# A change to a kernel

A Trainium2 kernel in raw Bass. Each change is traced through the code before it is run; then its result is given, and at the end why.

## The inputs

From the reference program:

~~~python
kernel_name = 'mk_seq_postln_d1_jaxref_r4_5f08f1'
~~~

The reference program's inputs, by name, type and shape:

~~~text
L0_attn_x: float32 [2, 2048, 256]
L0_attn_w_in: float32 [256, 1288]
L0_attn_conv_w: float32 [768, 4]
L0_attn_conv_b: float32 [768]
L0_attn_dt_bias: float32 [8]
L0_attn_a_log: float32 [8]
L0_attn_d_skip: float32 [8]
L0_attn_norm_w: float32 [512]
L0_attn_w_out: float32 [512, 256]
L0_attn_w_fc: float32 [256, 1024]
L0_attn_w_proj: float32 [1024, 256]
L0_ffn_w1_w: float32 [1024, 256]
L0_ffn_w1_s: float32 [1024]
L0_ffn_w2_w: float32 [1024, 256]
L0_ffn_w2_s: float32 [1024]
L0_ffn_h1_w: float32 [1024, 1024]
L0_ffn_h1_s: float32 [1024]
L0_ffn_h2_w: float32 [1024, 1024]
L0_ffn_h2_s: float32 [1024]
L0_ffn_w3_w: float32 [256, 1024]
L0_ffn_w3_s: float32 [256]
~~~

## The kernel

This version passes the check below. Parts that the changes do not touch are left out, as marked.

~~~python
from contextlib import ExitStack
import concourse.bass as bass
from concourse import mybir
F32 = mybir.dt.float32
F32R = mybir.dt.float32r
I32 = mybir.dt.int32
BF16 = mybir.dt.bfloat16
ALU = mybir.AluOpType
ACT = mybir.ActivationFunctionType
AX = mybir.AxisListType
P = 128
TILE = 512
CH = TILE // P
D = 256
KD = D // P
INNER = 512
KI = INNER // P
HEADS = 8
HDIM = INNER // HEADS
CONV = INNER + 2 * P
MC = CONV // P
TAPS = 4
HALO = TAPS - 1
PROJ = 2 * INNER + 2 * P + HEADS
HID = 4 * D
KH = HID // P
# ... lines 27 to 31 left out
CONV_ORDER = (4, 0, 1, 2, 3, 5)
# ... lines 33 to 53 left out
HEAD = orders([f"xbc{m}" for m in CONV_ORDER] + [f"z{c}" for c in range(CH)], ["dtv"])
FIRST = orders(act_items(False, True), dve_items(True))
# ... lines 56 to 58 left out
ACT_BANKS, DVE_BANKS = 2, 3
# ... lines 60 to 66 left out
class Where:
# ... lines 68 to 71 left out
    def act(self, name):
        return self.base[0] + self.orders[0].index(name)
    def dve(self, name):
        return self.base[1] + self.orders[1].index(name)
    def hi(self, name):
# ... lines 77 to 81 left out
def ge(eng, s, value):
    if not (isinstance(value, int) and value <= 0):
        eng.wait_ge(s, value)
def post_ln_block(nc, x, x_t, w_in, conv_w, conv_b, dt_bias, a_log, d_skip, norm_w, w_out, w_fc, w_proj,
                  w_ffn, s1, s2, sh1, sh2, s3, out, seq_len):
    N = x.shape[0]
    TILES = N // TILE
    SEQ_TILES = seq_len // TILE
    PIECE = FFN_WORDS // TILES
    HALVES = 2
    PART = PIECE // HALVES
    LOW = PIECE // CHECKS
    assert PIECE * TILES == FFN_WORDS and LOW * CHECKS == PIECE and CHECKS == 2 * HALVES
    w_head, w_first = Where(HEAD, 0, ()), Where(FIRST, 0, (HEAD,))
# ... lines 96 to 99 left out
    with ctx:
        def sb(name, shape, dt=F32, into=ctx):
            return into.enter_context(nc.sbuf_tensor(name, shape, dt))
        def sem(name):
            return ctx.enter_context(nc.semaphore(name))
        class Steps:
            def __init__(self, eng, s, base):
                self.eng, self.s, self.base, self.n = eng, s, base, 0
            def mark(self, ins):
                self.n += 1
                ins.then_inc(self.s, 1)
                return self.n
            def wait(self, n):
                self.eng.wait_ge(self.s, self.base + n)
            def link(self, ins):
                self.wait(self.mark(ins))
        def layer_norm_stats(step, src, bn, mv, eps):
# ... lines 117 to 125 left out
            step.link(ts(mv[:, 1, :], mv[:, 1, :], 1.0 / D, eps, ALU.mult, ALU.add))
            return nc.vector.scalar_tensor_tensor(out=mv[:, 1, :], in0=mv[:, 2, :], scalar=0.25,
                                                  in1=mv[:, 1, :], op0=ALU.mult, op1=ALU.add)
        STAT_STEPS = CH + 6
        rows = lambda ap, at: (ap.rearrange("n f -> (n f)")[bass.ds(at, TILE * D)]
                               .rearrange("(c p f) -> p c f", p=P, f=D))
        banks = [ctx.enter_context(nc.psum_tensor(f"bank{i}", [P, 512], F32)) for i in range(8)]
        raw = nc.dram_tensor("ffn_raw", (P, FFN_WORDS), F32, kind="Internal").ap()
        rs_dram = nc.dram_tensor("x_rstd_row", (1, TILE), F32, kind="Internal").ap()
        x1_dram = nc.dram_tensor("x1_rows", (N, D), F32, kind="Internal").ap()
        ident, ones = sb("ident", [P, P]), sb("ones", [P, P])
        eps = sb("eps", [P, 4])
        lowsum = sb("lowsum", [P, TILES * CHECKS])
        w_in_hi, w_in_lo = sb("w_in_hi", [P, KD, PROJ], F32R), sb("w_in_lo", [P, KD, PROJ], F32R)
        w1_sb, w2_sb = (w[:].rearrange("p k n -> p (k n)")[:, 0:KD * HID].rearrange("p (k n) -> p k n", k=KD)
                        for w in (w_in_hi, w_in_lo))
        x_in = sb("x_in", [P, CH, D])
# ... lines 143 to 148 stand in the diff
        s_wlo = sem("weight_lo_ready")
        s_nega = sem("neg_a_ready")
# ... lines 151 to 154 left out
        def load_ffn(sp, name, dst, s):
            at, k, n = FFN_COLS[name]
            sp.dma_start(dst[:].bitcast(F32), raw[:, at:at + k * n].rearrange("p (k n) -> p k n", k=k)).then_inc(s, 16)
        a_ctx = ctx.enter_context(ExitStack())
        A = lambda name, shape, dt=F32: sb(name, shape, dt, a_ctx)
# ... lines 160 to 166 left out
        w_fc_hi, w_fc_lo = A("w_fc_hi", [P, KD, HID], F32R), A("w_fc_lo", [P, KD, HID], F32R)
        w_pj_hi, w_pj_lo = A("w_pj_hi", [P, KH, D], F32R), A("w_pj_lo", [P, KH, D], F32R)
        conv_w_sb, conv_b_sb = A("conv_w_sb", [P, MC, TAPS]), A("conv_b_sb", [P, MC])
        dt_bias_b, neg_a, dskip_b = A("dt_bias_b", [P, HEADS]), A("neg_a", [P, HEADS]), A("dskip_b", [P, HEADS])
        norm_w_sb, a_log_b = A("norm_w_sb", [P, KI]), A("a_log_b", [P, HEADS])
        x_res = A("x_res", [P, CH, D])
        junk = A("junk", [P, INNER])
        xT = A("xT", [P, KD, TILE])
        x_rstd = A("x_rstd", [P, TILE])
        xnT_hi, xnT_lo = A("xnT_hi", [P, KD, TILE], F32R), A("xnT_lo", [P, KD, TILE], F32R)
        xp = A("xp", [P, MC, HALO + TILE])
        xc = A("xc", [P, MC, TILE])
        z_s = A("z_s", [P, CH, INNER])
        w_dt = A("w_dt", [P, KD, 2 * HEADS], F32R)
# ... lines 181 to 186 left out
        ssx, lnx, rsx, ssy, lny, rsy, ssh, lnh, r2h = (stat[:, i, :] for i in range(9))
        bn, mv, rsv = A("bn", [P, CH, 6]), A("mv", [P, 3, CH]), A("rsv", [P, CH])
        cum_l, cum_s = A("cum_l", [P, P], F32R), A("cum_s", [P, P], F32R)
        to_l, from_s = A("to_l", [P, HEADS, P], F32R), A("from_s", [P, CH, P], F32R)
        E = A("E", [P, 2, HEADS, P])
        GB = A("GB", [P, 2, 2 * P])
        xt, u, ud, y = (A(n, [P, 2, INNER]) for n in ("xt", "u", "ud", "y"))
        S = A("S", [P, 2, INNER])
        tmp = A("tmp", [P, INNER])
# ... lines 196 to 205 stand in the diff
        xh = chk_xh[:, PART:].rearrange("p (c n) -> p c n", c=CH)
        st_bank = banks[5]
# ... lines 208 to 215 stand in the diff
        s_xT = sem("xT_loaded")
        s_rsx = sem("x_rstd_ready")
        s_rsd = sem("x_rstd_stored")
        s_rsl = sem("x_rstd_spread")
        s_xn = sem("xn_ready")
        s_xnh = sem("xn_hi_ready")
        s_xnl = sem("xn_lo_ready")
# ... lines 223 to 227 left out
        s_ad = sem("act_item_drained")
# ... lines 229 to 236 left out
        s_wdt = sem("dt_weights_ready")
        s_cv = sem("conv_ready")
        s_xc = sem("xc_ready")
        s_halo = sem("halo_kept")
        s_start = sem("halo_and_state_cleared")
# ... lines 242 to 271 left out
        s_ds = sem("dve_step")
# ... lines 273 to 275 left out
        with nc.Block() as block:
            @block.sync
            def _(sp):
                def load_x(t, at):
                    ge(sp, s_rsx, t)
                    src = x.rearrange("n f -> (n f)")[bass.ds(at, TILE * D)].rearrange("(p c f) -> p c f", c=CH, f=D)
                    sp.dma_start(x_in[:], src).then_inc(s_x, 16)
                def load_xT(t, at):
                    ge(sp, s_xnl, t)
                    sp.dma_start(xT[:], x_t[:, bass.ds(at, TILE)].rearrange("(k p) n -> p k n", p=P)).then_inc(s_xT, 16)
                def spread_rstd(t):
# ... lines 287 to 293 stand in the diff
                    ge(sp, s_xh, t)
                    sp.dma_start(x_res[:], rows(x, at)).then_inc(s_xres, 16)
                def load_half(n, at):
                    ge(sp, s_sum, 2 * n)
                    sp.dma_start(chk, w_ffn[:, bass.ds(at, PART)]).then_inc(s_chk, 16)
                def copy_piece(at):
                    sp.dma_start(raw[:, bass.ds(at, PIECE)], w_ffn[:, bass.ds(at, PIECE)]).then_inc(s_raw, 16)
                def store_x1(t, at):
# ... lines 302 to 324 stand in the diff
                load_x(2, 2 * TILE * D)
                load_half(2, 2 * PART)
                def tile(i, at, at_x, at_xT, at_out, piece, half, next_half):
                    load_residual(i, at)
                    if at_xT is not None:
# ... lines 330 to 357 left out
                sp.wait_ge(s_rsx, TILES)
# ... lines 359 to 362 left out
            def _(pe):
# ... lines 364 to 375 left out
                def xbc(w, m):
                    b = act_item(w, f"xbc{m}")
                    cols = slice(INNER + m * P, INNER + (m + 1) * P)
                    for k in range(KD):
                        last = three(b[:], w_in_hi[:, k, cols], w_in_lo[:, k, cols],
                                     xnT_hi[:, k, :], xnT_lo[:, k, :], k == 0, k == KD - 1)
                    last.then_inc(s_ai, 1)
# ... lines 383 to 414 left out
                def exponents(w, i, c, n):
# ... lines 416 to 418 left out
                    src = to_l[:, n * 4:n * 4 + 4, :].rearrange("p h l -> p (h l)")
                    pe.matmul(b[:], from_s[:, c, :], src, start=True, stop=True).then_inc(s_di, 1)
                def sums(t):
                    pe.wait_ge(s_a, t + 1)
                    pe.wait_ge(s_sup, CH * t + 1)
                    pe.matmul(st_bank[:, 0:P], a4[:].rearrange("p r n -> p (r n)"), tri_mid[:], start=True, stop=True)
                    for n, tri in enumerate((tri_le, tri_gt)):
                        last = pe.matmul(st_bank[:, P + n * CH * HEADS:P + (n + 1) * CH * HEADS], tri[:], a, start=True,
                                         stop=True)
                    last.then_inc(s_cum, 1)
# ... lines 429 to 485 left out
                def iteration(w, i, mlp, more):
# ... lines 487 to 512 left out
                    if mlp:
                        fc(w, 5)
                    turn_x(w, i, 2)
                    if mlp:
                        proj(i - 1, 4)
# ... lines 518 to 523 stand in the diff
                        proj(i - 1, 5)
                    turn_y(w, i, 1)
# ... lines 526 to 528 left out
                    if mlp:
# ... lines 530 to 559 left out
                    if more:
                        sums(i + 1)
                        z_rows(w, 2)
                    turn_h(w, 0)
# ... lines 564 to 584 stand in the diff
                iteration(w_last, TILES - 1, True, False)
                proj(TILES - 1, 0)
# ... lines 587 to 592 left out
            def _(act):
                LOG_EXP = "natural_log_exp_and_others"
                act.sem_inc(s_ad, ACT_BANKS)
# ... lines 596 to 598 left out
                    act.wait_ge(s_ai, w.act(name) + 1)
                    return banks[w.act_bank(name)]
# ... lines 601 to 613 stand in the diff
                    nc.scalar.activation(flat3(xnT_hi), flat3(xT), ACT.Copy).then_inc(s_xnh, 1)
                def xbc(w, t, m):
                    b = item(w, f"xbc{m}")
                    if m == CONV_ORDER[0]:
                        ge(act, s_halo, t)
                    nc.scalar.activation(xp[:, m, HALO:], b[:], ACT.Copy)
                    nc.scalar.activation(xc[:, m, :], b[:], ACT.Copy,
                                         scale=conv_w_sb[:, m, TAPS - 1:TAPS]).then_inc(s_ad, 1)
                def softplus(step, w):
                    act.wait_ge(s_dd, w.dve("dtv") + 1 + DVE_BANKS)
                    step.link(nc.scalar.activation(ab_dt, v_dt, ACT.Abs))
                    step.link(nc.scalar.activation(e_dt, ab_dt, ACT.Exp, scale=-1.0))
                    nc.scalar.activation(ln_dt, e_dt, ACT.Ln, bias=eps[:, 2:3]).then_inc(s_dtl, 1)
                def z_silu(w, t, c):
                    b = item(w, f"z{c}")
                    if c == 0:
                        ge(act, s_y, CH * t)
                    nc.scalar.activation(z_s[:, c, :], b[:], ACT.Silu).then_inc(s_ad, 1)
                def conv_silu(t, n):
                    m = CONV_ORDER[n]
                    act.wait_ge(s_cv, MC * t + n + 1)
                    nc.scalar.activation(xc[:, m, :], xc[:, m, :], ACT.Silu,
                                         bias=conv_b_sb[:, m:m + 1]).then_inc(s_xc, 1)
                def rows(w, i, c):
                    b = item(w, f"xt{c}")
                    if c >= 2:
                        act.wait_ge(s_skip, CH * i + c - 1)
                    nc.scalar.activation(xt[:, c % 2, :], b[:], ACT.Copy).then_inc(s_ad, 1)
                def scores(w, i, c):
# ... lines 643 to 646 left out
                    nc.scalar.activation(GB[:, c % 2, :], b[:, 0:2 * P], ACT.Copy).then_inc(s_ad, 1)
# ... lines 648 to 669 left out
                def low_sum(i, n):
                    act.wait_ge(s_low, CHECKS * i + n + 1)
                    part = chk[:, n % HALVES * LOW:(n % HALVES + 1) * LOW]
                    nc.scalar.activation(part, part.bitcast(I32), ACT.Copy,
                                         accum_out=lowsum[:, bass.ds(CHECKS * i + n, 1)]).then_inc(s_sum, 1)
                def hT(w):
# ... lines 676 to 686 left out
                def fc(w, t, j):
# ... lines 688 to 690 left out
                    nc.scalar.activation(m_fc[:, j % 2, :], b[:], ACT.Relu).then_inc(s_ad, 1)
                def fc_square(w, t, j):
                    m = m_fc[:, j % 2, :]
                    act.wait_ge(s_ad, w.act(f"fc{j}") + 1 + ACT_BANKS)
                    nc.scalar.activation(m, m, ACT.Square).then_inc(s_m, 1)
                    if j >= MB:
# ... lines 697 to 702 stand in the diff
                    step = Steps(act, s_as, X_STEPS + DT_STEPS + per * i)
                    rows(w, i, 0)
                    if mlp:
                        fc_square(before, i - 1, 2)
                    scores(w, i, 0)
# ... lines 708 to 713 stand in the diff
                        x_rms(step, i + 1)
                    low_sum(i, 0)
                    if mlp:
                        fc(w, i - 1, 3)
                    rows(w, i, 1)
                    if mlp:
# ... lines 720 to 725 stand in the diff
                    low_sum(i, 1)
                    yT(w, 0)
                    if mlp:
                        fc(w, i - 1, 5)
                    rows(w, i, 2)
                    if mlp:
# ... lines 732 to 737 stand in the diff
                    if mlp:
                        fc(w, i - 1, 6)
                        fc_square(w, i - 1, 6)
                    yT(w, 1)
                    if mlp:
# ... lines 743 to 767 left out
                    if more:
                        z_silu(w, i + 1, 0)
                        conv_silu(i + 1, 0)
                        z_silu(w, i + 1, 1)
# ... lines 772 to 783 stand in the diff
                        conv_silu(i + 1, 4)
                    fc_square(w, i, 1)
                    fc(w, i, 2)
                    if more:
                        conv_silu(i + 1, 5)
                    assert step.n == (per if more else C_STEPS), step.n
# ... lines 790 to 820 stand in the diff
                with act.Fori(2, TILES - 1) as i:
                    iteration(w_loop(i), i, w_loop(i - 1), True)
# ... lines 823 to 829 left out
            def _(pool):
                pool.memset(ident[:], 0.0).then_inc(s_masks, 1)
                pool.memset(ones[:], 1.0).then_inc(s_masks, 1)
# ... lines 833 to 840 left out
                pool.affine_select(out=tri_gt[:], in_=ones[:], compare_op=ALU.is_gt, fill=0.0, base=0,
                                   pattern=[[-1, P]], channel_multiplier=1).then_inc(s_masks, 1)
                pool.affine_select(out=half, in_=ones[:], compare_op=ALU.is_ge, fill=0.0, base=P // 2 - 1,
                                   pattern=[[0, P]], channel_multiplier=-1).then_inc(s_masks, 1)
                pool.memset(rsv[:], 0.0).then_inc(s_masks, 1)
# ... lines 846 to 863 stand in the diff
                        to_l[:], cum_l[:].bitcast(F32).unsqueeze(1).broadcast_to([P, HEADS, P]),
                        own_head[:].unsqueeze(2).broadcast_to([P, HEADS, P]), ALU.mult).then_inc(s_dop, 1)
                    nc.gpsimd.tensor_tensor(
                        from_s[:], cum_s[:].bitcast(F32).unsqueeze(1).broadcast_to([P, CH, P]),
                        own_chunk[:].unsqueeze(2).broadcast_to([P, CH, P]), ALU.mult).then_inc(s_dop, 1)
# ... lines 869 to 872 left out
                def m_lo_part(t, j):
                    pool.wait_ge(s_mh, KH * t + j + 1)
                    nc.gpsimd.tensor_tensor(m_lo[:, j % MB, :], m_fc[:, j % 2, :], m_hi[:, j % MB, :].bitcast(F32),
                                            ALU.subtract).then_inc(s_ml, 1)
                def chunk_totals(i):
                    pool.wait_ge(s_dec, i + 1)
                    nc.gpsimd.tensor_tensor(dec[:, 2, :], dec[:, 0, :], dec[:, 1, :], ALU.mult).then_inc(s_tot, 1)
                def make_u(w, i, c):
                    pool.wait_ge(s_ad, w.act(f"xt{c}") + 1 + ACT_BANKS)
                    if c >= 2:
                        pool.wait_ge(s_si, CH * i + c - 1)
                    nc.gpsimd.tensor_tensor(heads(u[:, c % 2, :]), heads(xt[:, c % 2, :]),
                                            bc(dt[:, c * HEADS:(c + 1) * HEADS]), ALU.mult).then_inc(s_u, 1)
                def make_ud(w, i, c):
                    pool.wait_ge(s_u, CH * i + c + 1)
                    nc.gpsimd.tensor_tensor(heads(ud[:, c % 2, :]), heads(u[:, c % 2, :]),
                                            bc(dec[:, 1, c * HEADS:(c + 1) * HEADS]), ALU.mult).then_inc(s_ud, 1)
                def make_skip(w, i, c):
# ... lines 891 to 893 left out
                    nc.gpsimd.tensor_tensor(heads(y[:, c % 2, :]), heads(xt[:, c % 2, :]), bc(dskip_b[:]),
                                            ALU.mult).then_inc(s_skip, 1)
                def decay_state(i, c):
# ... lines 897 to 900 left out
                    nc.gpsimd.tensor_tensor(heads(S[:, o, :]), heads(S[:, b, :]),
                                            bc(dec[:, 2, c * HEADS:(c + 1) * HEADS]), ALU.mult).then_inc(s_sdec, 1)
                def iteration(w, i, mlp, more, norm):
                    make_u(w, i, 0)
# ... lines 905 to 916 stand in the diff
                    if norm:
                        x1_rstd(i - 2)
# ... lines 919 to 924 stand in the diff
                    make_u(w, i, 3)
                    make_ud(w, i, 3)
                    make_skip(w, i, 3)
                    decay_state(i, 3)
# ... lines 929 to 935 stand in the diff
                    iteration(w_loop(i), i, True, True, True)
# ... lines 937 to 942 left out
            def _(dve):
                dve.sem_inc(s_dd, DVE_BANKS)
                dve.sem_inc(s_sup, 1)
                dve.sem_inc(s_pjd, 1)
# ... lines 947 to 953 stand in the diff
                    dve.wait_ge(s_di, w.dve(name) + 1)
                    return banks[w.dve_bank(name)]
                def lo_part(w, name, hi, lo):
                    dve.wait_ge(s_hi, w.hi(name) + 1)
                    nc.vector.tensor_tensor(lo, banks[w.dve_bank(name)][:], hi.bitcast(F32),
# ... lines 959 to 965 stand in the diff
                    dve.wait_ge(s_xnh, t + 1)
                    nc.vector.tensor_tensor(flat3(xnT_lo), flat3(xT), flat3(xnT_hi).bitcast(F32),
                                            ALU.subtract).then_inc(s_xnl, 1)
                def tap(step, w, t, m, n):
                    if n == 0:
                        dve.wait_ge(s_ad, w.act(f"xbc{m}") + 1 + ACT_BANKS)
                    else:
                        step.wait(taps[m])
                    ins = nc.vector.scalar_tensor_tensor(out=xc[:, m, :], in0=xp[:, m, n:n + TILE],
                                                         scalar=conv_w_sb[:, m, n:n + 1], in1=xc[:, m, :],
                                                         op0=ALU.mult, op1=ALU.add)
                    if n == TAPS - 2:
                        ins.then_inc(s_cv, 1)
                    else:
                        taps[m] = step.mark(ins)
                def bias_dt(w, t):
                    b = item(w, "dtv")[:, 0:CH * 2 * HEADS].rearrange("p (c n) -> p c n", c=CH)
                    nc.vector.tensor_tensor(chunks(v_dt), b[:, :, HEADS:], per_chunk(dt_bias_b[:]),
                                            ALU.add).then_inc(s_vdt, 1)
                    dve.wait_ge(s_vdt, t + 1)
                    nc.vector.tensor_tensor(chunks(v_dt), b[:, :, 0:HEADS], chunks(v_dt), ALU.add).then_inc(s_dd, 1)
                def dt_and_a(step, t):
                    dve.wait_ge(s_dtl, t + 1)
                    step.link(nc.vector.tensor_scalar(c_dt, e_dt, 1.0, -1.0, ALU.add, ALU.add))
                    step.link(nc.vector.tensor_tensor(r_dt, e_dt, c_dt, ALU.subtract))
                    step.link(nc.vector.tensor_tensor(l_dt, ln_dt, r_dt, ALU.add))
                    step.link(nc.vector.scalar_tensor_tensor(out=dt, in0=v_dt, scalar=0.0, in1=l_dt,
                                                             op0=ALU.max, op1=ALU.add))
                    nc.vector.tensor_tensor(a4[:].rearrange("p r (c h) -> p r c h", c=CH),
                                            chunks(dt).unsqueeze(1).broadcast_to([P, 4, CH, HEADS]),
                                            neg_a[:].unsqueeze(1).unsqueeze(1).broadcast_to([P, 4, CH, HEADS]),
                                            ALU.mult).then_inc(s_a, 1)
                def sums_lo(t):
                    dve.wait_ge(s_chi, 2 * t + 2)
                    for n, dst in enumerate((cum_l, cum_s)):
                        r = slice(n * 64 + 32, n * 64 + 64)
                        nc.vector.tensor_tensor(dst[r, :], st_bank[r, 0:P], dst[r, :].bitcast(F32),
                                                ALU.subtract).then_inc(s_clo, 1)
# ... lines 1004 to 1032 left out
                def state(step, i, c):
# ... lines 1034 to 1036 left out
                    ins = nc.vector.tensor_tensor(o, o, st_bank[:], ALU.add)
# ... lines 1038 to 1057 left out
                def low_bits(i, n):
                    if n % HALVES == 0:
                        dve.wait_ge(s_chk, 32 * i + 16 * (n // HALVES) + 16)
                    part = chk[:, n % HALVES * LOW:(n % HALVES + 1) * LOW].bitcast(I32)
                    nc.vector.tensor_scalar(part, part, LOW_BITS, None,
                                            ALU.bitwise_and).then_inc(s_low, 1)
                def hT(w):
                    for k in range(KD):
                        lo_part(w, f"hT{k}", hT_hi[:, k, :], hT_lo[:, k, :])
                def m_lo_part(t, j):
                    dve.wait_ge(s_mh, KH * t + j + 1)
                    nc.vector.tensor_tensor(m_lo[:, j % MB, :], m_fc[:, j % 2, :], m_hi[:, j % MB, :].bitcast(F32),
                                            ALU.subtract).then_inc(s_mld, 1)
                def x_plus_h(t, w):
                    dve.wait_ge(s_dd, w.dve(f"wo{CH - 1}") + 1 + DVE_BANKS)
                    nc.vector.tensor_tensor(xh, x_res[:], h[:], ALU.add).then_inc(s_xh, 1)
                def sum_x1(t):
# ... lines 1075 to 1078 left out
                    for c in range(CH):
                        nc.vector.scalar_tensor_tensor(
                            out=x1[:, c, :], in0=pj_banks[c // 2][:, (c % 2) * D:(c % 2 + 1) * D],
                            scalar=r2h[:, c:c + 1], in1=xh[:, c, :], op0=ALU.mult, op1=ALU.add).then_inc(s_pjd, 1)
                def norm_x1(t):
# ... lines 1084 to 1086 left out
                    assert step.n == STAT_STEPS
                def scale_x1(t):
                    dve.wait_ge(s_rsv, t + 1)
                    for c in range(CH):
                        nc.vector.tensor_scalar(x1[:, c, :], x1[:, c, :], mv[:, 0, c:c + 1], rsv[:, c:c + 1],
                                                ALU.subtract, ALU.mult).then_inc(s_x1, 1)
# ... lines 1093 to 1099 stand in the diff
                    y_off(w, i, 0)
                    y_diag(step, w, i, 0)
# ... lines 1102 to 1180 left out
                    assert step.n == (per if more else CM_STEPS), step.n
                nc.vector.memset(keep[:], -1).then_inc(s_start, 1)
                for n, t in enumerate(range(SEQ_TILES - 1, TILES, SEQ_TILES)):
# ... lines 1184 to 1190 stand in the diff
                nc.vector.tensor_reduce(own_chunk[:], ident[:].rearrange("p (r c h) -> p c r h", c=CH, h=HEADS),
                                        AX.XY, ALU.add).then_inc(s_own, 1)
# ... lines 1193 to 1240 stand in the diff
                    iteration(w_loop(i), i, w_loop(i - 1), True, True)
                iteration(w_last, TILES - 1, w_loop(TILES - 2), False, True)
# ... lines 1243 to 1292 left out
        with nc.Block() as block:
            @block.sync
            def _(sp):
# ... lines 1296 to 1318 left out
            def _(pe):
# ... lines 1320 to 1332 left out
                def tile(i, exact, more, first):
                    def two(o, w, hi, lo, first, last, rows_out=False):
                        for n, v in enumerate((lo, hi)):
                            ww, vv = (w, v) if exact else (w.bitcast(F32), v.bitcast(F32))
                            a_, b_ = (vv, ww) if rows_out else (ww, vv)
                            ins = pe.matmul(o, a_, b_, start=first and n == 0, stop=last and n == 1,
# ... lines 1339 to 1396 left out
            def _(act):
# ... lines 1398 to 1428 left out
            def _(pool):
# ... lines 1430 to 1434 left out
            def _(dve):
# ... lines 1436 to 1449 left out
                def tile(i, more, first):
                    def lo(n, hi, lo):
# ... lines 1452 to 1472 left out
                    for n in range(KH, 3 * KH):
                        dve.wait_ge(s_gd, NBA * i + n + 1 + B_ACT_BANKS)
                        hi, lo_ = (hB_hi, hB_lo) if n < 2 * KH else (hA_hi, hA_lo)
# ... lines 1476 to 1546 left out
~~~

## The check

Each version is built for the chip and then run in the instruction-level simulator with its race detector on. The run must end, and the outputs must be finite and agree with the reference within bounds. A version can fail by a data race, a semaphore race, a deadlock, NaN or inf, wrong values, a read of memory that it has not written, or a refusal by the build. The simulator fills memory that was never written with NaN and refuses most reads of bytes that still belong to an earlier tile.

## Change 1, to the kernel above

~~~diff
--- before.py
+++ after.py
@@ -143,6 +143,16 @@
         scale = sb("scale", [P, 4, KH])
         s_params = sem("params_loaded")
         s_masks = sem("masks_ready")
+        s_xh0 = sem("x_half_loaded")
+        s_diag = sem("x_rstd_diagonal_ready")
+        s_rs0 = sem("x_rstd_spread_by_pe")
+        s_xn0 = sem("xn_half_ready")
+        s_xnh0 = sem("xn_half_hi_ready")
+        s_xnl0 = sem("xn_half_lo_ready")
+        s_wz = sem("w_z_staged")
+        s_whx, s_wlx = sem("w_xbc_hi_ready"), sem("w_xbc_lo_ready")
+        s_cvp = sem("conv_ready_by_pool")
+        s_ptap = sem("pool_tap_step")
         s_stage = [sem(f"{n}_staged") for n in ("w_in", "w_out", "w_fc", "w_proj")]
         s_nw = sem("w_out_scaled")
         s_whi = sem("weight_hi_ready")
@@ -196,10 +206,12 @@
         half = tmp[:, 0:P]
         yT_hi, yT_lo = A("yT_hi", [P, KI, P], F32R), A("yT_lo", [P, KI, P], F32R)
         h = A("h", [P, CH, D])
-        hT_hi, hT_lo = A("hT_hi", [P, KD, TILE], F32R), A("hT_lo", [P, KD, TILE], F32R)
+        hT = A("hT", [P, 2, KD, TILE], F32R)
+        hT_hi, hT_lo = hT[:, 0], hT[:, 1]
         MB = 3
         m_fc = A("m_fc", [P, 2, TILE])
-        m_hi, m_lo = A("m_hi", [P, MB, TILE], F32R), A("m_lo", [P, MB, TILE], F32R)
+        m = A("m", [P, 2, MB, TILE], F32R)
+        m_hi, m_lo = m[:, 0], m[:, 1]
         x1 = A("x1", [P, CH, D])
         chk_xh = A("chk_xh", [P, PART + CH * D])
         chk = chk_xh[:, 0:PART]
@@ -208,8 +220,10 @@
         pj_banks = banks[6:8]
         staged = [(xp[:].rearrange("p m n -> p (m n)")[:, 0:KD * PROJ], w_in_hi, w_in_lo, w_in),
                   (x1[:].rearrange("p c n -> p (c n)"), w_out_hi, w_out_lo, w_out),
-                  (E[:].rearrange("p b h n -> p (b h n)"), w_fc_hi, w_fc_lo, w_fc),
-                  (chk_xh[:, 0:KH * D], w_pj_hi, w_pj_lo, w_proj)]
+                  (hT[:].rearrange("p b k n -> p (b k n)").bitcast(F32), w_fc_hi, w_fc_lo, w_fc),
+                  (m[:].rearrange("p b j n -> p (b j n)")[:, 0:KH * D].bitcast(F32), w_pj_hi, w_pj_lo, w_proj)]
+        w_in_st = staged[0][0].rearrange("p (k n) -> p k n", k=KD)
+        XBC, Z = slice(INNER, PROJ), slice(0, INNER)
         flat3 = lambda ap: ap[:].rearrange("p k n -> p (k n)")
         s_x = sem("x_loaded")
         s_xres = sem("x_kept")
@@ -287,7 +301,7 @@
                     row = rs_dram[0, :]
                     sp.wait_ge(s_rsx, t + 1)
                     sp.dma_start(row.rearrange("(p c) -> p c", c=CH), rsx).then_inc(s_rsd, 16)
-                    sp.wait_ge(s_rsd, 16 * t + 16)
+                    sp.wait_ge(s_rsd, 16 * t)
                     ge(sp, s_xn, t)
                     sp.dma_start(x_rstd[:], row.partition_broadcast(P)).then_inc(s_rsl, 16)
                 def load_residual(t, at):
@@ -302,23 +316,25 @@
                     sp.wait_ge(s_x1, CH * t + CH)
                     sp.dma_start(rows(x1_dram, at), x1[:]).then_inc(s_x1o, 16)
                 sp.sem_inc(s_x1o, 1)
-                load_x(0, 0)
+                for n, sm_ in enumerate((s_xh0, s_x)):
+                    part = rows(x, 0)[:, 2 * n:2 * n + 2, :]
+                    sp.dma_start(x_in[:, 2 * n:2 * n + 2, :], part).then_inc(sm_, 16)
+                w_in_rows = w_in.rearrange("(k p) n -> p k n", p=P)
+                sp.dma_start(w_in_st[:, :, XBC], w_in_rows[:, :, XBC]).then_inc(s_stage[0], 16)
                 load_xT(0, 0)
-                for (dst, hi, lo, src), s in zip(staged, s_stage):
+                for dst, src in ((a_log_b, a_log.partition_broadcast(P)),
+                                 (dt_bias_b, dt_bias.partition_broadcast(P)),
+                                 (dskip_b, d_skip.partition_broadcast(P)),
+                                 (norm_w_sb, norm_w), (conv_w_sb, conv_w), (conv_b_sb, conv_b)):
+                    sp.dma_start(dst[:], src).then_inc(s_params, 16)
+                sp.dma_start(w_in_st[:, :, Z], w_in_rows[:, :, Z]).then_inc(s_wz, 16)
+                for (dst, hi, lo, src), s in zip(staged[1:], s_stage[1:]):
                     sp.dma_start(dst.rearrange("p (k n) -> p k n", n=src.shape[1]),
                                  src.rearrange("(k p) n -> p k n", p=P)).then_inc(s, 16)
-                    if s is s_stage[0]:
-                        for dst, src in ((a_log_b, a_log.partition_broadcast(P)),
-                                         (dt_bias_b, dt_bias.partition_broadcast(P)),
-                                         (dskip_b, d_skip.partition_broadcast(P)),
-                                         (norm_w_sb, norm_w), (conv_w_sb, conv_w), (conv_b_sb, conv_b)):
-                            sp.dma_start(dst[:], src).then_inc(s_params, 16)
-                spread_rstd(0)
                 load_residual(0, 0)
                 load_x(1, TILE * D)
                 load_xT(1, TILE)
                 spread_rstd(1)
-                sp.wait_ge(s_wlo, len(staged))
                 load_half(0, 0)
                 copy_piece(0)
                 load_half(1, PART)
@@ -518,6 +534,8 @@
                     turn_b(w, i, 2)
                     exponents(w, i, 2, 0)
                     exponents(w, i, 2, 1)
+                    if not mlp:
+                        pe.wait_ge(s_wlo, 2)
                     out_rows(w, i, 0)
                     if mlp:
                         fc(w, 6)
@@ -564,21 +582,30 @@
                     turn_h(w, 1)
                     if more:
                         z_rows(w, 3)
+                    if not mlp:
+                        pe.wait_ge(s_wlo, 3)
                     fc(w, 0, w)
                     fc(w, 1)
                     fc(w, 2)
                 pe.wait_ge(s_masks, MASKS)
                 w = w_head
+                pe.wait_ge(s_diag, CH)
+                pe.matmul(pj_banks[0][:], ones[:], y[:].rearrange("p b n -> p (b n)")[:, 0:TILE], start=True,
+                          stop=True).then_inc(s_rs0, 1)
                 pe.wait_ge(s_wdt, 2)
+                pe.wait_ge(s_xnl0, 1)
                 dt_rows(w, 0)
+                pe.wait_ge(s_wlx, 1)
+                for m in CONV_ORDER[:3]:
+                    xbc(w, m)
+                sums(0)
+                for m in CONV_ORDER[3:]:
+                    xbc(w, m)
                 pe.wait_ge(s_wlo, 1)
-                for m in CONV_ORDER:
-                    xbc(w, m)
                 for c in range(CH):
                     z_rows(w, c)
-                sums(0)
-                pe.wait_ge(s_wlo, len(staged))
                 iteration(w_first, 0, False, True)
+                pe.wait_ge(s_wlo, 4)
                 iteration(w_loop(1), 1, True, True)
                 with pe.Fori(2, TILES - 1) as i:
                     iteration(w_loop(i), i, True, True)
@@ -601,13 +628,15 @@
                 def hi_part(w, name, dst):
                     act.wait_ge(s_di, w.dve(name) + 1)
                     nc.scalar.activation(dst, banks[w.dve_bank(name)][:], ACT.Copy).then_inc(s_hi, 1)
-                def x_rms(step, t):
-                    act.wait_ge(s_x, 16 * t + 16)
+                def x_rms(step, t, halves=False):
+                    act.wait_ge(s_xh0 if halves else s_x, 16 * t + 16)
                     for c in range(CH):
+                        if halves and c == CH // 2:
+                            act.wait_ge(s_x, 16)
                         step.link(nc.scalar.activation(junk[:, 0:D], x_in[:, c, :], ACT.Square,
                                                        accum_out=ssx[:, c:c + 1]))
                     step.link(nc.scalar.activation(lnx, ssx, ACT.Ln, scale=1.0 / D, bias=eps[:, 0:1]))
-                    ge(act, s_rsd, 16 * t)
+                    ge(act, s_rsd, 16 * t - 16)
                     nc.scalar.activation(rsx, lnx, ACT.Exp, scale=-0.5).then_inc(s_rsx, 1)
                 def xn_hi(t):
                     act.wait_ge(s_xn, t + 1)
@@ -697,6 +726,11 @@
                         act.wait_ge(s_pj, KH * t + j - MB + 1)
                     act.wait_ge(s_m, KH * t + j + 1)
                     nc.scalar.activation(m_hi[:, j % MB, :], m, ACT.Copy).then_inc(s_mh, 1)
+                def split_hi(n):
+                    act.wait_ge(s_stage[n], 16)
+                    if n == 1:
+                        act.wait_ge(s_nw, KI)
+                    nc.scalar.activation(flat3(staged[n][1]), staged[n][0], ACT.Copy).then_inc(s_whi, 1)
                 def iteration(w, i, before, more):
                     mlp = before is not None
                     per = C_STEPS + X_STEPS + DT_STEPS
@@ -708,6 +742,8 @@
                     act.preload_act_table_set(LOG_EXP)
                     chunk_decays(i)
                     decays(w, i, 0)
+                    if not mlp:
+                        split_hi(1)
                     if mlp:
                         h_rms(i - 1, before)
                     if more:
@@ -720,6 +756,8 @@
                         fc_square(w, i - 1, 3)
                     scores(w, i, 1)
                     decays(w, i, 1)
+                    if not mlp:
+                        split_hi(2)
                     if mlp:
                         fc(w, i - 1, 4)
                         fc_square(w, i - 1, 4)
@@ -732,6 +770,8 @@
                         fc_square(w, i - 1, 5)
                     scores(w, i, 2)
                     decays(w, i, 2)
+                    if not mlp:
+                        split_hi(3)
                     if more:
                         xn_hi(i + 1)
                     gate_rms(step, w, i, 0)
@@ -772,12 +812,16 @@
                         conv_silu(i + 1, 1)
                         sums_hi(i + 1)
                         z_silu(w, i + 1, 2)
+                    if not mlp:
+                        act.wait_ge(s_wlo, 3)
                     hT(w)
                     if more:
                         z_silu(w, i + 1, 3)
                         conv_silu(i + 1, 2)
                         conv_silu(i + 1, 3)
                     fc(w, i, 0)
+                    if not mlp:
+                        act.wait_ge(s_wlo, 4)
                     fc_square(w, i, 0)
                     fc(w, i, 1)
                     if more:
@@ -790,31 +834,37 @@
                 step = Steps(act, s_as, 0)
                 act.preload_act_table_set(LOG_EXP)
                 act.wait_ge(s_masks, MASKS)
-                x_rms(step, 0)
+                x_rms(step, 0, halves=True)
                 act.wait_ge(s_stage[0], 16)
-                staged_dt = staged[0][0].rearrange("p (k n) -> p k n", k=KD)[:, :, PROJ - HEADS:]
-                nc.scalar.activation(w_dt[:, :, 0:HEADS], staged_dt, ACT.Copy).then_inc(s_wdt, 1)
-                nc.scalar.activation(flat3(w_in_hi), staged[0][0], ACT.Copy).then_inc(s_whi, 1)
-                w = w_head
-                xn_hi(0)
+                nc.scalar.activation(w_dt[:, :, 0:HEADS], w_in_st[:, :, PROJ - HEADS:], ACT.Copy).then_inc(s_wdt, 1)
+                nc.scalar.activation(w_in_hi[:, :, XBC], w_in_st[:, :, XBC], ACT.Copy).then_inc(s_whx, 1)
+                for k, (ready, done) in enumerate(((s_xn0, s_xnh0), (s_xn, s_xnh))):
+                    act.wait_ge(ready, 1)
+                    nc.scalar.activation(xnT_hi[:, k, :], xT[:, k, :], ACT.Copy).then_inc(done, 1)
                 act.wait_ge(s_params, 96)
                 nc.scalar.activation(neg_a[:], a_log_b[:], ACT.Exp).then_inc(s_nega, 1)
-                for j, m in enumerate(CONV_ORDER):
+                act.wait_ge(s_wz, 16)
+                nc.scalar.activation(w_in_hi[:, :, Z], w_in_st[:, :, Z], ACT.Copy).then_inc(s_whi, 1)
+                w = w_head
+                act.wait_ge(s_wlo, 1)
+                softplus(step, w)
+                for m in CONV_ORDER[:3]:
                     xbc(w, 0, m)
-                    if j == 3:
-                        softplus(step, w)
-                    if j % 2:
-                        n = j // 2 + 1
-                        act.wait_ge(s_stage[n], 16)
-                        if n == 1:
-                            act.wait_ge(s_nw, KI)
-                        nc.scalar.activation(flat3(staged[n][1]), staged[n][0], ACT.Copy).then_inc(s_whi, 1)
-                for c in range(CH):
-                    z_silu(w, 0, c)
-                for n in range(MC):
-                    conv_silu(0, n)
                 sums_hi(0)
-                act.wait_ge(s_wlo, len(staged))
+                for m in CONV_ORDER[3:]:
+                    xbc(w, 0, m)
+                head_silu = lambda ready, n, m: (act.wait_ge(ready, n), nc.scalar.activation(
+                    xc[:, m, :], xc[:, m, :], ACT.Silu, bias=conv_b_sb[:, m:m + 1]).then_inc(s_xc, 1))
+                head_silu(s_cv, 3, 4)
+                head_silu(s_cv, 4, 0)
+                z_silu(w, 0, 0)
+                head_silu(s_cvp, 1, 1)
+                z_silu(w, 0, 1)
+                head_silu(s_cv, 5, 2)
+                z_silu(w, 0, 2)
+                head_silu(s_cvp, 2, 3)
+                z_silu(w, 0, 3)
+                head_silu(s_cv, 6, 5)
                 assert step.n == X_STEPS + DT_STEPS
                 iteration(w_first, 0, None, True)
                 iteration(w_loop(1), 1, w_first, True)
@@ -846,18 +896,18 @@
                 pool.wait_ge(s_masks, MASKS - 2)
                 nc.gpsimd.tensor_scalar(never[:], tri_le[:], -1.0, FAR, ALU.add, ALU.mult).then_inc(s_masks, 1)
                 nc.gpsimd.tensor_tensor(tri_mid[:], tri_le[:], half, ALU.subtract).then_inc(s_masks, 1)
-                for n in range(1, len(staged)):
-                    st, hi, lo, _ = staged[n]
-                    pool.wait_ge(s_wlo, n)
-                    pool.wait_ge(s_whi, n + 1)
-                    nc.gpsimd.tensor_tensor(flat3(lo), st, flat3(hi).bitcast(F32), ALU.subtract).then_inc(s_wlo, 1)
+                pool.wait_ge(s_whx, 1)
+                nc.gpsimd.tensor_tensor(w_in_lo[:, :, XBC], w_in_st[:, :, XBC], w_in_hi[:, :, XBC].bitcast(F32),
+                                        ALU.subtract).then_inc(s_wlx, 1)
+                pool.wait_ge(s_whi, 1)
+                nc.gpsimd.tensor_tensor(w_in_lo[:, :, Z], w_in_st[:, :, Z], w_in_hi[:, :, Z].bitcast(F32),
+                                        ALU.subtract).then_inc(s_wlo, 1)
                 bc = lambda ap: ap.unsqueeze(2).broadcast_to([P, HEADS, HDIM])
                 heads = lambda ap: ap.rearrange("p (h d) -> p h d", h=HEADS)
                 def decay_operands(w, t):
                     pool.wait_ge(s_clo, 2 * t + 2)
                     if w is None:
                         pool.wait_ge(s_own, 4)
-                        pool.wait_ge(s_wlo, len(staged))
                     else:
                         pool.wait_ge(s_di, w.dve(f"dhi{CH - 1}") + 1)
                     nc.gpsimd.tensor_tensor(
@@ -905,12 +955,16 @@
                     chunk_totals(i)
                     make_ud(w, i, 0)
                     make_skip(w, i, 0)
+                    if not mlp:
+                        split_lo(1)
                     if mlp:
                         m_lo_part(i - 1, 2)
                     decay_state(i, 0)
                     make_u(w, i, 1)
                     make_ud(w, i, 1)
                     make_skip(w, i, 1)
+                    if not mlp:
+                        split_lo(2)
                     if mlp:
                         m_lo_part(i - 1, 4)
                     decay_state(i, 1)
@@ -919,6 +973,8 @@
                     make_u(w, i, 2)
                     make_ud(w, i, 2)
                     make_skip(w, i, 2)
+                    if not mlp:
+                        split_lo(3)
                     if mlp:
                         m_lo_part(i - 1, 6)
                     decay_state(i, 2)
@@ -929,7 +985,25 @@
                     m_lo_part(i, 0)
                     if more:
                         decay_operands(w, i + 1)
+                def head_taps(m):
+                    pool.wait_ge(s_ad, w_head.act(f"xbc{m}") + 1 + ACT_BANKS)
+                    for n in range(TAPS - 1):
+                        ins = nc.gpsimd.scalar_tensor_tensor(out=xc[:, m, :], in0=xp[:, m, n:n + TILE],
+                                                             scalar=conv_w_sb[:, m, n:n + 1], in1=xc[:, m, :],
+                                                             op0=ALU.mult, op1=ALU.add)
+                        if n == TAPS - 2:
+                            ins.then_inc(s_cvp, 1)
+                        else:
+                            ins.then_inc(s_ptap, 1)
+                            pool.wait_ge(s_ptap, (1, 3).index(m) * (TAPS - 2) + n + 1)
+                pool.wait_ge(s_start, 2 + TILES // SEQ_TILES)
+                head_taps(1)
                 decay_operands(None, 0)
+                head_taps(3)
+                def split_lo(n):
+                    st, hi, lo, _ = staged[n]
+                    pool.wait_ge(s_whi, n + 1)
+                    nc.gpsimd.tensor_tensor(flat3(lo), st, flat3(hi).bitcast(F32), ALU.subtract).then_inc(s_wlo, 1)
                 iteration(w_first, 0, False, True, False)
                 iteration(w_loop(1), 1, True, True, False)
                 with pool.Fori(2, TILES - 1) as i:
@@ -947,7 +1021,7 @@
                 heads = lambda ap: ap.rearrange("p (h d) -> p h d", h=HEADS)
                 per_chunk = lambda ap: ap.unsqueeze(1).broadcast_to([P, CH, HEADS])
                 chunks = lambda ap: ap.rearrange("p (c h) -> p c h", c=CH)
-                F_STEPS = MC * (TAPS - 2) + 4
+                F_STEPS, HEAD_STEPS = MC * (TAPS - 2) + 4, 4 * (TAPS - 2) + 4
                 taps = {}
                 CM_STEPS = CH + 1
                 def item(w, name):
@@ -959,7 +1033,7 @@
                                             ALU.subtract).then_inc(s_dd, 1)
                 def norm_x(t):
                     dve.wait_ge(s_xT, 16 * t + 16)
-                    dve.wait_ge(s_rsl, 16 * t + 16)
+                    dve.wait_ge(s_rsl, 16 * t)
                     nc.vector.tensor_tensor(xT[:], xT[:], x_rstd[:].unsqueeze(1).broadcast_to([P, KD, TILE]),
                                             ALU.mult).then_inc(s_xn, 1)
                 def xn_lo(t):
@@ -1093,7 +1167,7 @@
                 def iteration(w, i, before, more, norm):
                     mlp = before is not None
                     per = F_STEPS + CM_STEPS
-                    step = Steps(dve, s_ds, F_STEPS + per * i)
+                    step = Steps(dve, s_ds, HEAD_STEPS + per * i)
                     mask_exponents(w, 0)
                     low_bits(i, 0)
                     scores(w, i, 0)
@@ -1184,7 +1258,7 @@
                     dve.wait_ge(s_start, n + 1)
                     nc.vector.memset(keep[:, t:t + 1], 0).then_inc(s_start, 1)
                 step = Steps(dve, s_ds, 0)
-                norm_x(0)
+                dve.sem_inc(s_cv, 2)
                 dve.wait_ge(s_masks, MASKS)
                 nc.vector.reduce_sum(own_head[:], ident[:].rearrange("p (j h) -> p h j", h=HEADS),
                                      AX.X).then_inc(s_own, 1)
@@ -1193,48 +1267,46 @@
                 nc.vector.memset(cum_l[P // 2:P, :].bitcast(F32), -1.0).then_inc(s_own, 1)
                 nc.vector.memset(cum_s[0:P // 2, :].bitcast(F32), 1.0).then_inc(s_own, 1)
                 w = w_head
+                dve.wait_ge(s_rsx, 1)
+                for c in range(CH):
+                    nc.vector.tensor_scalar(y[:].rearrange("p b n -> p (b n)")[:, c * P:(c + 1) * P], ident[:],
+                                            rsx[:, c:c + 1], None, ALU.mult).then_inc(s_diag, 1)
                 dve.wait_ge(s_wdt, 1)
-                staged_dt = staged[0][0].rearrange("p (k n) -> p k n", k=KD)[:, :, PROJ - HEADS:]
-                nc.vector.tensor_tensor(w_dt[:, :, HEADS:], staged_dt, w_dt[:, :, 0:HEADS].bitcast(F32),
+                nc.vector.tensor_tensor(w_dt[:, :, HEADS:], w_in_st[:, :, PROJ - HEADS:], w_dt[:, :, 0:HEADS].bitcast(F32),
                                         ALU.subtract).then_inc(s_wdt, 1)
-                dve.wait_ge(s_whi, 1)
-                nc.vector.tensor_tensor(flat3(w_in_lo), staged[0][0], flat3(w_in_hi).bitcast(F32),
-                                        ALU.subtract).then_inc(s_wlo, 1)
-                xn_lo(0)
+                dve.wait_ge(s_xT, 16)
+                dve.wait_ge(s_rs0, 1)
+                for k, done in enumerate((s_xn0, s_xn)):
+                    nc.vector.tensor_tensor(xT[:, k, :], xT[:, k, :], pj_banks[0][:], ALU.mult).then_inc(done, 1)
+                for k, (ready, done) in enumerate(((s_xnh0, s_xnl0), (s_xnh, s_xnl))):
+                    dve.wait_ge(ready, 1)
+                    nc.vector.tensor_tensor(xnT_lo[:, k, :], xT[:, k, :], xnT_hi[:, k, :].bitcast(F32),
+                                            ALU.subtract).then_inc(done, 1)
+                bias_dt(w, 0)
+                dve.wait_ge(s_params, 96)
+                dve.wait_ge(s_nega, 1)
+                nc.vector.tensor_scalar(neg_a[:], neg_a[:], -1.0, None, ALU.mult).then_inc(s_nega, 1)
+                dve.wait_ge(s_wlo, 1)
+                nc.vector.memset(xp[:, :, 0:HALO], 0.0).then_inc(s_start, 1)
+                dve.wait_ge(s_start, 2 + TILES // SEQ_TILES)
+                dve.wait_ge(s_nega, 2)
+                dt_and_a(step, 0)
+                for n in range(TAPS - 1):
+                    tap(step, w, 0, 4, n)
+                for n in range(TAPS - 1):
+                    tap(step, w, 0, 0, n)
+                sums_lo(0)
                 dve.wait_ge(s_stage[1], 16)
-                dve.wait_ge(s_params, 96)
                 for k in range(KI):
                     part = staged[1][0][:, k * D:(k + 1) * D]
                     nc.vector.tensor_scalar(part, part, norm_w_sb[:, k:k + 1], None, ALU.mult).then_inc(s_nw, 1)
-                dve.wait_ge(s_wlo, 1)
-                nc.vector.memset(xp[:, :, 0:HALO], 0.0).then_inc(s_start, 1)
-                dve.wait_ge(s_nega, 1)
-                nc.vector.tensor_scalar(neg_a[:], neg_a[:], -1.0, None, ALU.mult).then_inc(s_nega, 1)
-                dve.wait_ge(s_start, 2 + TILES // SEQ_TILES)
-                bias_dt(w, 0)
-                tap(step, w, 0, 4, 0)
-                tap(step, w, 0, 0, 0)
-                tap(step, w, 0, 4, 1)
-                tap(step, w, 0, 0, 1)
-                tap(step, w, 0, 4, 2)
-                tap(step, w, 0, 0, 2)
-                tap(step, w, 0, 1, 0)
-                tap(step, w, 0, 2, 0)
-                tap(step, w, 0, 1, 1)
-                tap(step, w, 0, 2, 1)
-                tap(step, w, 0, 1, 2)
-                tap(step, w, 0, 2, 2)
-                dve.wait_ge(s_nega, 2)
-                dt_and_a(step, 0)
-                tap(step, w, 0, 3, 0)
-                tap(step, w, 0, 5, 0)
-                tap(step, w, 0, 3, 1)
-                tap(step, w, 0, 5, 1)
-                tap(step, w, 0, 3, 2)
-                tap(step, w, 0, 5, 2)
+                for n in range(TAPS - 1):
+                    tap(step, w, 0, 2, n)
+                for n in range(TAPS - 1):
+                    tap(step, w, 0, 5, n)
+                dve.wait_ge(s_cvp, 2)
                 halo(0)
-                sums_lo(0)
-                assert step.n == F_STEPS
+                assert step.n == HEAD_STEPS
                 iteration(w_first, 0, None, True, False)
                 iteration(w_loop(1), 1, w_first, True, False)
                 with dve.Fori(2, TILES - 1) as i:
~~~

### Trace

1. Hunks in order.
 - New semaphores.
 - `hT` and `m` become joint F32R buffers. w_fc is staged in `hT` and w_proj in `m`, in place of `E` and `chk_xh`. `w_in_st`, `XBC` and `Z` are new names.
 - `spread_rstd` waits `16 * t`.
 - SP prologue: x in two halves, w_in in two parts, the six `s_params` loads after xT, no spread for tile 0, no `s_wlo` wait before `load_half`.
 - PE: `s_wlo` waits are spread out, a diagonal matmul goes into bank 6, head items are reordered.
 - ACT: `x_rms` gains halves, `split_hi` moves into iteration 0, the head is rewritten.
 - Pool: `w_in_lo` in two parts, `split_lo` in iteration 0, `head_taps` for m=1 and 3.
 - DVE: `HEAD_STEPS`, `s_rsl` wait `16 * t`, head rewritten, `bias_dt` moved.

2. Staging sizes. `hT` holds 2·2·512 = 2048 words a partition, and w_fc needs KD·HID = 2·1024 = 2048. `m` holds 2·3·512 = 3072, and w_proj takes 8·256 = 2048. w_in takes 2·1288 = 2576 of the 3090 in `xp`. All fit, and the joint tensors add no bytes.

3. Are `hT` and `m` overwritten before staging is read? `s_wlo` counts Z to 1, then `split_lo(1..3)` to 2, 3 and 4. In iteration 0 ACT has `act.wait_ge(s_wlo, 3)` before `hT(w)` and `act.wait_ge(s_wlo, 4)` before `fc_square(w, i, 0)`, which first writes `m_hi`. The DVE lo parts follow `s_hi` and `s_mh`. PE waits 2 before `out_rows`, 3 before `fc`, and 4 before iteration 1, where `proj` first runs. These waits cover the reuse.

4. Does the diagonal give the right 1/rms? The halves are loaded through `rows`, so partition p, chunk c is row c·128+p. DVE writes `y[p, c*128+j] = ident[p,j]*rsx[p,c]`, and ones.T @ y puts rsx[j,c] in column c·128+j of every partition, matching xT column order. PE waits `s_masks` and `s_diag` = 4, DVE waits `s_rs0`, and 512 fp32 fill exactly one bank. For tile 1, `Exp` rewrites `rsx` only after ACT waited `s_xn0`, which follows DVE's reads. Sound.

5. Counts without tile 0's spread: t=1 is the first store, so `s_rsd` reaches 16 = 16·1 and `s_rsl` 16 = 16·1; t=2 gives 32. `ge(act, s_rsd, 16 * t - 16)` gives 0 at t=1 and 16 at t=2, which is store 1. `s_x` gets 16 from the second half and 32 from tile 1. These agree. The tail of the sync block is partly left out.

6. Does the head deadlock? PE runs rs0, `dt_rows`, three xbc items, then `sums(0)`, which needs `s_a` from `dt_and_a`. That needs `s_dtl` from `softplus`, which ACT issues before any xbc drain, after `s_wlo` = 1 and `bias_dt`. Pool reaches `s_wlo` 1 from `s_whx` and `s_whi`, both earlier on ACT. ACT then drains xbc 4, 0 and 1, and `sums_hi` follows `sums`. Pool's `head_taps(1)` needs the third item, and `decay_operands` needs `s_clo` from `sums_lo`, placed after taps 4 and 0. No cycle appears.

7. Convolution counts. `dve.sem_inc(s_cv, 2)` plus four tap groups gives 6; ACT waits 3, 4, 5 and 6 for m=4, 0, 2 and 5, and `s_cvp` 1 and 2 for m=1 and 3. `s_ptap` waits are 1, 2, 3 and 4. `HEAD_STEPS` = 4·2+4 = 12, matching 8 marks and 4 links. `halo(0)` follows `s_cvp` = 2, so Pool's reads of the old halo are finished.

8. Who writes `xp` over the staged w_in? ACT's first `xbc` follows `s_wlo` = 1 and `s_dd` from `bias_dt`, which comes after DVE's w_dt read. The DVE halo memset follows its own `s_wlo` wait. Covered.

9. Moved reads of parameters. The six loads, among them `(dt_bias_b, dt_bias.partition_broadcast(P))`, each add 16 to `s_params`. Before the change DVE ran `dve.wait_ge(s_params, 96)` ahead of the norm_w scaling and only later `bias_dt(w, 0)`. Now the order is `bias_dt(w, 0)`, then `dve.wait_ge(s_params, 96)`. Inside, `bias_dt` executes `nc.vector.tensor_tensor(chunks(v_dt), b[:, :, HEADS:], per_chunk(dt_bias_b[:]), ALU.add)`, so it reads `dt_bias_b`. Does another wait imply the load?

10. The DVE waits ahead of it are `s_start` for its own memsets, `s_masks`, `s_rsx` 1, `s_wdt` 1, `s_xT` 16, `s_rs0` 1, `s_xnh0` 1, `s_xnh` 1 and, through `item`, `s_di` for dtv.
 - `s_rsx` rests on the x halves.
 - `s_wdt` rests on `s_stage[0]`.
 - `s_xT` is the DMA issued just before the parameters.
 - `s_xnh0` and `s_xnh` are raised by ACT before its own `act.wait_ge(s_params, 96)`.
 - `s_di` comes from PE, whose printed waits are `s_masks`, `s_diag`, `s_wdt`, `s_xnl0`; the body of `dt_rows` is left out, but its operands are xn and w_dt, not parameters.
 
 None carries `s_params`.

11. Could queue order stand in? The parameter loads are issued after xT on the same SP queue, so an xT completion says nothing about them. The Trainium skill's DMA page states that completion is not FIFO per issuing engine and that only the full semaphore count shows landed data. Nothing therefore orders the DMA's write of `dt_bias_b` before the Vector read.

12. The other parameters: ACT's `neg_a` Exp and `xbc` scale follow its `s_params` wait, and Pool's taps read `conv_w_sb` after `s_ad` from those items. DVE taps and the norm_w scaling come after the moved wait. Only `dt_bias_b` is exposed.

13. Weighing. The missing order on `dt_bias_b` holds on every schedule. By the time dtv is ready, several compute stages have passed since that small load was issued, so the bytes have probably landed, and an unwritten read (NaN) is the less likely face. Pool's `scalar_tensor_tensor` is a minor build risk on which the Trainium skill does not say. The forecast is a data race reported between the DMA write of `dt_bias_b` and the read in `bias_dt(w, 0)`.

Verdict before the run: it fails with a data race (chance of passing: 5 in 100).

### Result

The version was refused by the build.

~~~text
ValueError: I-3388: Engine Pool is invalid for TensorScalarPtr instruction. Must be DVE. A scalar_tensor_tensor runs only on the Vector engine (DVE), and the compiler refuses the program. Use nc.vector.scalar_tensor_tensor
  line 1616, in kernel: post_ln_block(nc, *args, out, seq)
  line 879, in post_ln_block: @block.gpsimd
  line 1000, in _: head_taps(1)
  line 991, in head_taps: ins = nc.gpsimd.scalar_tensor_tensor(out=xc[:, m, :], in0=xp[:, m, n:n + TILE],
~~~

## Trying a fix

Step 13 named this build risk: `head_taps(1)`, line 991, puts `scalar_tensor_tensor` on Pool, which I-3388 reserves for DVE; `head_taps(3)` shares it. A repair needs Pool multiply and add through idle `ud`, each linked. Steps 9 to 12 expose `dt_bias_b`; the `s_params` wait must precede `bias_dt`.

~~~diff
--- before.py
+++ after.py
@@ -988,13 +988,18 @@
                 def head_taps(m):
                     pool.wait_ge(s_ad, w_head.act(f"xbc{m}") + 1 + ACT_BANKS)
+                    at = (1, 3).index(m)
                     for n in range(TAPS - 1):
-                        ins = nc.gpsimd.scalar_tensor_tensor(out=xc[:, m, :], in0=xp[:, m, n:n + TILE],
-                                                             scalar=conv_w_sb[:, m, n:n + 1], in1=xc[:, m, :],
-                                                             op0=ALU.mult, op1=ALU.add)
+                        done = at * (2 * TAPS - 3) + 2 * n + 1
+                        nc.gpsimd.tensor_tensor(ud[:, 0, :], xp[:, m, n:n + TILE],
+                                                conv_w_sb[:, m, n:n + 1].broadcast_to([P, TILE]),
+                                                ALU.mult).then_inc(s_ptap, 1)
+                        pool.wait_ge(s_ptap, done)
+                        ins = nc.gpsimd.tensor_tensor(xc[:, m, :], xc[:, m, :], ud[:, 0, :], ALU.add)
                         if n == TAPS - 2:
                             ins.then_inc(s_cvp, 1)
+                            pool.wait_ge(s_cvp, at + 1)
                         else:
                             ins.then_inc(s_ptap, 1)
-                            pool.wait_ge(s_ptap, (1, 3).index(m) * (TAPS - 2) + n + 1)
+                            pool.wait_ge(s_ptap, done + 1)
                 pool.wait_ge(s_start, 2 + TILES // SEQ_TILES)
                 head_taps(1)
@@ -1283,6 +1288,6 @@
                     nc.vector.tensor_tensor(xnT_lo[:, k, :], xT[:, k, :], xnT_hi[:, k, :].bitcast(F32),
                                             ALU.subtract).then_inc(done, 1)
+                dve.wait_ge(s_params, 96)
                 bias_dt(w, 0)
-                dve.wait_ge(s_params, 96)
                 dve.wait_ge(s_nega, 1)
                 nc.vector.tensor_scalar(neg_a[:], neg_a[:], -1.0, None, ALU.mult).then_inc(s_nega, 1)
~~~

Pool already runs `tensor_tensor` with broadcast operands, so the new pair should build. `s_ptap` reaches 5 for m=1 and 10 for m=3, and `s_cvp` still reaches 2. `ud` is next written by Pool's own `make_ud`, after the waits, and no space is added. The parameter loads need no DVE progress, so the moved wait adds no cycle. The DVE block was not yet built and the left-out tail may hold a stale count; those are the main risks. Chance of passing: 77 in 100.

The patched version was refused by the build.

~~~text
DOES NOT COMPILE: [INTERNAL_ERROR] [NCC_INLA001] Unhandled exception with message: === BIR verification failed ===
Reason: Instruction output is consumed by FP32r matmult I-626 but is not rounded to FP32r
Instruction: I-65
Opcode: DMACopy
Instruction Source: (DMACopy: I-65)Source Kernel "kernel:"File "kernel.py",line 332
Output index: 0
Argument AP:
Access Pattern: [[2048,128],[1024,2],[1,1024]]
Offset: 0
Memory Location: {hT}@SB<0,189792>(128x8192)#Internal DebugInfo: <hT||[128, 2, 2, 512]>
[cut]
~~~

### A second try, on top of the first

The first fault is gone: no Pool refusal shows. This one, which it hid, comes from BIR verification: DMACopy I-65 writes float32 into `hT`, 2048 words per partition in two runs of 1024, and FP32r matmult I-626 consumes `hT`. That is the w_fc staging entry; `bitcast(F32)` does not round. The w_proj entry in `m` has the same slip. The message is cut after it. Here staging goes into plain F32 bytes instead. `h` and `m_fc` hold 1024 words each, together the 2048 of w_fc, and stay idle until `out_rows` and `fc`. For w_proj, `chk_xh` is plain, but `load_half(0, 0)` overwrites it, so that split must finish in the head, counted as the second `s_whi` and `s_wlo`; w_out and w_fc become third and fourth.

~~~diff
--- before.py
+++ after.py
@@ -206,9 +206,10 @@
         half = tmp[:, 0:P]
         yT_hi, yT_lo = A("yT_hi", [P, KI, P], F32R), A("yT_lo", [P, KI, P], F32R)
-        h = A("h", [P, CH, D])
+        h_fc = A("h_fc", [P, CH * D + 2 * TILE])
+        h = h_fc[:, 0:CH * D].rearrange("p (c n) -> p c n", c=CH)
         hT = A("hT", [P, 2, KD, TILE], F32R)
         hT_hi, hT_lo = hT[:, 0], hT[:, 1]
         MB = 3
-        m_fc = A("m_fc", [P, 2, TILE])
+        m_fc = h_fc[:, CH * D:].rearrange("p (b n) -> p b n", b=2)
         m = A("m", [P, 2, MB, TILE], F32R)
         m_hi, m_lo = m[:, 0], m[:, 1]
@@ -221,6 +222,6 @@
         staged = [(xp[:].rearrange("p m n -> p (m n)")[:, 0:KD * PROJ], w_in_hi, w_in_lo, w_in),
                   (x1[:].rearrange("p c n -> p (c n)"), w_out_hi, w_out_lo, w_out),
-                  (hT[:].rearrange("p b k n -> p (b k n)").bitcast(F32), w_fc_hi, w_fc_lo, w_fc),
-                  (m[:].rearrange("p b j n -> p (b j n)")[:, 0:KH * D].bitcast(F32), w_pj_hi, w_pj_lo, w_proj)]
+                  (h_fc[:], w_fc_hi, w_fc_lo, w_fc),
+                  (chk_xh[:, 0:KH * D], w_pj_hi, w_pj_lo, w_proj)]
         w_in_st = staged[0][0].rearrange("p (k n) -> p k n", k=KD)
         XBC, Z = slice(INNER, PROJ), slice(0, INNER)
@@ -336,4 +337,5 @@
                 load_xT(1, TILE)
                 spread_rstd(1)
+                sp.wait_ge(s_wlo, 2)
                 load_half(0, 0)
                 copy_piece(0)
@@ -536,5 +538,5 @@
                     exponents(w, i, 2, 1)
                     if not mlp:
-                        pe.wait_ge(s_wlo, 2)
+                        pe.wait_ge(s_wlo, 4)
                     out_rows(w, i, 0)
                     if mlp:
@@ -771,6 +773,4 @@
                     scores(w, i, 2)
                     decays(w, i, 2)
-                    if not mlp:
-                        split_hi(3)
                     if more:
                         xn_hi(i + 1)
@@ -846,4 +846,5 @@
                 act.wait_ge(s_wz, 16)
                 nc.scalar.activation(w_in_hi[:, :, Z], w_in_st[:, :, Z], ACT.Copy).then_inc(s_whi, 1)
+                split_hi(3)
                 w = w_head
                 act.wait_ge(s_wlo, 1)
@@ -903,4 +904,7 @@
                 nc.gpsimd.tensor_tensor(w_in_lo[:, :, Z], w_in_st[:, :, Z], w_in_hi[:, :, Z].bitcast(F32),
                                         ALU.subtract).then_inc(s_wlo, 1)
+                pool.wait_ge(s_whi, 2)
+                nc.gpsimd.tensor_tensor(flat3(w_pj_lo), staged[3][0], flat3(w_pj_hi).bitcast(F32),
+                                        ALU.subtract).then_inc(s_wlo, 1)
                 bc = lambda ap: ap.unsqueeze(2).broadcast_to([P, HEADS, HDIM])
                 heads = lambda ap: ap.rearrange("p (h d) -> p h d", h=HEADS)
@@ -974,6 +978,4 @@
                     make_ud(w, i, 2)
                     make_skip(w, i, 2)
-                    if not mlp:
-                        split_lo(3)
                     if mlp:
                         m_lo_part(i - 1, 6)
@@ -1008,5 +1010,5 @@
                 def split_lo(n):
                     st, hi, lo, _ = staged[n]
-                    pool.wait_ge(s_whi, n + 1)
+                    pool.wait_ge(s_whi, n + 2)
                     nc.gpsimd.tensor_tensor(flat3(lo), st, flat3(hi).bitcast(F32), ALU.subtract).then_inc(s_wlo, 1)
                 iteration(w_first, 0, False, True, False)
~~~

No staging load now lands in an F32R tensor, and the space total is unchanged. `s_whi` and `s_wlo` both run to 4; PE's wait for 4 before `out_rows` keeps `h` and `m_fc` until w_fc is split. `load_half(0, 0)` waits for 2, which Pool reaches without that load. Risks: left-out Pool waits that need `out_rows`, a stale count in the left-out SP tail, and another verifier rule behind this one. Chance of passing: 66 in 100.

The patched version passed the check.

The run confirms that the build accepts the patched version and that it ends, free of races, with values in bounds; it was not run on a chip. It cures both refusals. That `ud`, `h` and `m_fc` are idle rests partly on left-out lines. It gives up staging in `hT` and `m`, moves the w_proj split back to the head, raises PE's wait before `out_rows` from 2 to 4, and puts an SP wait on `s_wlo`, for 2, back before `load_half(0, 0)`. In the first message I-3388 names the refused instruction, not a rule; and the Pool multiply and add is one possible repair, since the taps could also have gone back to DVE. No run tested the `dt_bias_b` hunk alone.

## Why change 1 failed

Two rules of the build decide the case. The first is the engine restriction on `scalar_tensor_tensor`. Before the change the convolution taps stood in `tap` on DVE, with `nc.vector.scalar_tensor_tensor`, which is why the same operation was accepted there.

The second is a rule on data types: a load from a kernel input whose output an FP32r matmul consumes must be rounded to FP32r by the DMA that writes it. A DMA of float32 words does not round, and a view through `bitcast(F32)` changes only how the write is described, not which tensor the matmul reads. By the printed waits ACT and DVE rewrite `hT` after the w_fc split and before the `fc` matmuls read it, so the build refuses the write by its tensor, although no such matmul would meet the staged bytes. Before the change w_fc and w_proj were staged in `E` and `chk_xh`, which are plain F32, and among the places that held these weights only the split parts `w_fc_hi`, `w_pj_hi` and their lo parts were F32R.

On a chip. The build refuses this version, so no program exists and nothing reaches a chip.

The trace in hindsight. Step 7 checked the counts of `head_taps`, `s_ptap` and `s_cvp` and the place of `halo(0)`, but not whether `nc.gpsimd.scalar_tensor_tensor` is legal on Pool. Step 13 then noted it as "a minor build risk" and ranked a data race above it. A build refusal precedes any simulation, so it had to be settled first. The printed code gave a hint: every other `scalar_tensor_tensor` shown is on `nc.vector`, while the other printed Pool arithmetic uses `tensor_tensor` and one `tensor_scalar` with constant scalars. That pointed at the risk without stating the rule.

Steps 2 and 3 weighed the new staging places by size and reuse only. They did not ask whether a DMA may fill an F32R tensor that a matmul reads, which is the second refusal.

Steps 9 to 11 found that `bias_dt` reads `dt_bias_b` ahead of `dve.wait_ge(s_params, 96)`. No run shows a race there, since neither refused build was simulated. The patched version puts that wait before `bias_dt(w, 0)`.

To carry over. When a change moves an operation to another engine's queue, or a load into a tensor of another data type, settle whether the build accepts that instruction and that write before tracing semaphores, since a refusal by the build comes ahead of any race.
